# A change to a kernel

A Trainium2 kernel in Tile for eight cores. Each change is traced through the code before it is run; then its result is given, and at the end why.

## The inputs

From the reference program:

~~~python
kernel_name = 'mk_adaln_d1_jaxref_r8_92bda3'
~~~

The reference program's inputs, by name, type and shape, before any split over the cores:

~~~text
L0_attn_x: bfloat16 [4, 1024, 128]
L0_attn_Wq: bfloat16 [128, 128]
L0_attn_Wk: bfloat16 [128, 128]
L0_attn_Wv: bfloat16 [128, 128]
L0_attn_Wo: bfloat16 [128, 128]
L0_ffn_rw1: bfloat16 [128, 128]
L0_ffn_rb1: bfloat16 [128]
L0_ffn_rw2: bfloat16 [128, 8]
L0_ffn_rb2: bfloat16 [8]
L0_ffn_we1: bfloat16 [8, 128, 512]
L0_ffn_be1: bfloat16 [8, 512]
L0_ffn_we2: bfloat16 [8, 512, 128]
L0_ffn_be2: bfloat16 [8, 128]
L0_c: bfloat16 [4, 128]
L0_wmod: bfloat16 [128, 768]
~~~

## The kernel

This version passes the check below. Lines that stand in the diff are not repeated here, as marked.

~~~python
import math
from collections import deque
from contextlib import ExitStack
import numpy as np
import concourse.bass as bass
from concourse import mybir
F32 = mybir.dt.float32
F32R = mybir.dt.float32r
BF = mybir.dt.bfloat16
AF = mybir.ActivationFunctionType
OP = mybir.AluOpType
AX = mybir.AxisListType
PSUM = bass.MemoryType.PSUM
ET = mybir.EngineType
D = 128
NT = 8
NQ = 4
NH = 16
HD = 8
NE = 8
EPS = 1e-5
ORDER = (0, 2, 1, 3)
LEAD = 5
def input_shard_spec():
    b = ("core_a", "core_b")
    return {"L0_attn_x": (b, None, None), "L0_c": (b, None)}
def _rope_table():
    pos = np.arange(1024, dtype=np.float32)
    fr = np.exp(np.arange(0, HD, 2, dtype=np.float32) * np.float32(-math.log(10000.0) / HD)).astype(np.float32)
    ang = (pos[:, None] * fr[None, :]).astype(np.float32)
    return np.concatenate([np.cos(ang), -np.sin(ang)], axis=1).astype(np.float32)
def _const_table():
    t = np.zeros((128, 132), np.float32)
    t[:, 0:128] = np.eye(128)
    r = np.arange(128) // 32
    t[:, 128] = (r % 2 == 0)
    t[:, 129] = (r % 2 == 1)
    t[:, 130] = EPS
    t[:, 131] = -0.5
    return t
def kernel(tc, ins, outs):
    nc = tc.nc
    out = outs[0]
# ... lines 44 to 53 stand in the diff
        pex = es.enter_context(tc.tile_pool(name="pex", bufs=3, space=PSUM))
        pmx = es.enter_context(tc.tile_pool(name="pmx", bufs=2, space=PSUM))
        pms = es.enter_context(tc.tile_pool(name="pms", bufs=1, space=PSUM))
        es.enter_context(tc.manual_schedule(engines={ET.PE, ET.DVE, ET.Activation, ET.Pool}))
        def ex1(shape=(128, 512), dt=F32):
            return pex.tile(list(shape), dt, tag="ex", name="ex")
        def mx2():
# ... lines 61 to 83 stand in the diff
        nc.sync.dma_start(out=rw1b[:], in_=ins["L0_ffn_rw1"][:, :])
        rw2b = cst.tile([128, 8], BF, name="rw2b")
        nc.sync.dma_start(out=rw2b[:], in_=ins["L0_ffn_rw2"][:, :])
        rb2b = cst.tile([1, 8], BF, name="rb2b")
# ... lines 88 to 109 stand in the diff
        nc.gpsimd.memset(ones[:], 1.0)
# ... lines 111 to 220 stand in the diff
        woT = cst.tile([128, 128], BF, name="woT")
        wos = cst.tile([128, 128], BF, name="wos")
        rb1h = cst.tile([128, 1], F32, name="rb1h")
        rw1 = cst.tile([128, 128], F32, name="rw1")
        rw2 = cst.tile([128, 8], F32, name="rw2")
        rb2 = cst.tile([1, 8], F32, name="rb2")
        dg = cst.tile([128, 3, 128], F32, name="dg")
        GB = cst.tile([128, 3, 128], F32, name="GB")
        w2s = cst.tile([128, NE, 4, 128], BF, name="w2s")
        be2s = cst.tile([1, NE, 128], BF, name="be2s")
# ... lines 231 to 250 stand in the diff
            nc.scalar.copy(woT[:], wop[:])
        def gb_rows():
            gp = ex1([128, 384])
            nc.tensor.matmul(gp[:], lhsT=ones[:], rhs=dg[:].rearrange("p a b -> p (a b)"), start=True, stop=True)
            nc.scalar.copy(GB[:].rearrange("p a b -> p (a b)"), gp[:])
        def w2_scale(e):
            nc.gpsimd.tensor_tensor(w2s[:, e], we2[:, e], GB[:, 0, :].unsqueeze(1).to_broadcast([128, 4, 128]), OP.mult)
            if e == NE - 1:
                nc.gpsimd.tensor_tensor(be2s[:], be2b[:], GB[0:1, 0, :].unsqueeze(1).to_broadcast([1, NE, 128]), OP.mult)
        ctx = cst.tile([128, NQ, NH, 8], BF, name="ctx")
        x1 = cst.tile([128, NQ, 128], F32, name="x1")
        h2T = cst.tile([128, 512], F32, name="h2T")
        h2b = cst.tile([128, 512], BF, name="h2b")
# ... lines 264 to 336 stand in the diff
            def mm(e_lo, e_hi):
                if e_lo == 0:
                    d["dn"] = pool([128, 4, 128])
                    dn = d["dn"]
                    nc.tensor.matmul(dn[:].rearrange("p e d -> p (e d)"), lhsT=onesb[:], rhs=be2s[:, 4 * e4:4 * e4 + 4, :].rearrange("p e d -> p (e d)"), start=True, stop=False, skip_group_check=True)
                dn = d["dn"]
                for ei in range(e_lo, e_hi):
                    for b in range(4):
                        nc.tensor.matmul(dn[:, ei, :], lhsT=hS[:, 4 * e4 + ei, b, hsl], rhs=w2s[:, 4 * e4 + ei, b, :], start=False, stop=(b == 3), skip_group_check=True)
            def comb():
                dn = d["dn"]
                for ei in range(4):
                    e = 4 * e4 + ei
                    dst = fin if e == NE - 1 else acc
                    nc.vector.scalar_tensor_tensor(dst[:, qt, :], dn[:, ei, :], wts[:, qt, e:e + 1], acc[:, qt, :], OP.mult, OP.add)
            r = [lambda a=a: mm(a, a + 4 // parts) for a in range(0, 4, 4 // parts)]
            r.append(comb)
# ... lines 354 to 366 stand in the diff
        def s_step():
            i = sst["blk"]
            if i >= 128:
                return
            sst["blk"] += 1
            h, hf = divmod(i, 2)
            u, j = heads[h]
            qt, g = divmod(u, 4)
            if hf == 0:
                sst["mx"] = mx2()
            mx = sst["mx"]
            r = slice(64 * (j // 2), 64 * (j // 2) + 64)
            Q = QE if j % 2 == 0 else QO
            nc.tensor.matmul(mx[:, hf, :], lhsT=Q[r, g, qt * 128:(qt + 1) * 128], rhs=KT[r, g, hf * 512:(hf + 1) * 512], start=True, stop=True)
            if hf == 1:
                nc.vector.tensor_reduce(mrow[:, h:h + 1], mx[:].rearrange("p a k -> p (a k)"), AX.X, OP.max)
                row = 32 * j + 24
                nc.sync.dma_start(out=Q[row:row + 1, g, qt * 128:(qt + 1) * 128], in_=mrow[:, h:h + 1])
        Ps = {}
# ... lines 386 to 404 stand in the diff
            if i0 % 8 == 0:
                cts[u] = ms1([128, 512])
            ct = cts[u][:, 0:36].rearrange("p (a b) -> p a b", a=4)
            keep_warm(cts[u][:, 64:512], i0 % 8 == 0)
            for i in range(i0, i0 + 4):
                h, hf = divmod(i, 2)
                j = heads[h][1]
                P = Ps.pop(i)
                for kt in range(4):
                    nc.tensor.matmul(ct[:, j, :], lhsT=P[:, kt, :], rhs=V[:, 4 * hf + kt, 4 * g + j, :], start=(i % 8 == 0 and kt == 0), stop=(hf == 1 and kt == 3), skip_group_check=True)
            if i0 % 8 == 4:
# ... lines 416 to 430 stand in the diff
            for e in range(NE):
                for b2 in range(2):
                    s_step()
                    ex = ex1([128, 2, 256])
                    for i in range(2):
                        b = 2 * b2 + i
                        nc.tensor.matmul(ex[:, i, :], lhsT=we1[:, e, b * 128:(b + 1) * 128], rhs=h2b[:, 0:256], start=True, stop=True)
# ... lines 438 to 456 stand in the diff
            s_step()
            t_step(i)
# ... lines 459 to 508 stand in the diff
~~~

## The check

Each version is built for the chip and then run in the instruction-level simulator with its race detector on. The run must end, and the outputs must be finite and agree with the reference within bounds. A version can fail by a data race, a semaphore race, a deadlock, NaN or inf, wrong values, a read of memory that it has not written, or a refusal by the build. The simulator fills memory that was never written with NaN and refuses most reads of bytes that still belong to an earlier tile. Tile gives a tile its slot at its first write; tiles of one tag take their slots in the order in which the code first writes them, while other ready work may be reordered; a deadlock over slots is found when the kernel is built. The race detector takes semaphore waits and drains, with what follows from them, as order. Queue order serves between TensorE's matmuls and transposes, except in the row-tile case below; on another engine it does not order a compute instruction's write after an earlier compute instruction's read, whatever the distance. It also counts as data races, when nothing orders them, two engines on one PSUM bank and 32-partition quadrant, reads included; two matmuls from different row tiles of one tiling mode into one bank and quadrant; and two Pool instructions in which different Q7 cores both read or both write the same 16 partitions, the cores being counted from each operand's start partition. A wait on an engine's compute instruction covers its earlier compute instructions. Most reads of SBUF or PSUM bytes last written under another tensor's name are refused, padding included.

## Change 1, to the kernel above

~~~diff
--- before.py
+++ after.py
@@ -44,10 +44,8 @@
     x, c = ins["L0_attn_x"], ins["L0_c"]
     table = nc.inline_tensor(_rope_table(), name="rope_table")
     const_d = nc.inline_tensor(_const_table(), name="const_table")
-    pid = nc.sync.partition_id()
-    half = pid % 2
-    own0 = half * 512
-    oth0 = (1 - half) * 512
+    own0 = (nc.sync.partition_id() % 2) * 512
+    own_t = (nc.vector.partition_id() % 2) * 4
     with ExitStack() as es:
         cst = es.enter_context(tc.sbuf_pool(name="cst", bufs=1))
         wrk = es.enter_context(tc.sbuf_pool(name="wrk", bufs=2))
@@ -61,23 +59,29 @@
             return pmx.tile([128, 2, 512], F32, tag="mx", name="mx")
         def ms1(shape, dt=F32):
             return pms.tile(list(shape), dt, tag="ms", name="ms")
+        def rows(t, n):
+            return t.rearrange("(t p) d -> p t d", p=128)
         xt = cst.tile([128, NT, 128], BF, name="xt")
-        nc.sync.dma_start(out=xt[:, 0:4, :], in_=x[0, bass.ds(own0, 512), :].rearrange("(t p) d -> p t d", p=128))
-        nc.sync.dma_start(out=xt[:, 4:8, :], in_=x[0, bass.ds(oth0, 512), :].rearrange("(t p) d -> p t d", p=128))
-        pack = cst.tile([34, 128], BF, name="pack")
-        nc.scalar.dma_start(out=pack[33:34, :], in_=c[:, :])
-        nc.scalar.dma_start(out=pack[0:32, :], in_=ins["L0_ffn_be1"][:, :].rearrange("e (b h) -> (e b) h", h=128))
-        nc.scalar.dma_start(out=pack[32:33, :], in_=ins["L0_ffn_rb1"][:].rearrange("(o d) -> o d", o=1))
+        wqkv = cst.tile([128, 3, 128], BF, name="wqkv")
+        cb = cst.tile([128, 1], BF, name="cb")
+        nc.scalar.dma_start(out=cb[:], in_=c[:, :].rearrange("o d -> d o"))
+        nc.sync.dma_start(out=xt[:, 0:4, :], in_=rows(x[0, 0:512, :], 4))
+        nc.sync.dma_start(out=xt[:, 4:8, :], in_=rows(x[0, 512:1024, :], 4))
         cf = cst.tile([128, 132], F32, name="cf")
         nc.gpsimd.dma_start(out=cf[:], in_=const_d[:, :])
         wmod = cst.tile([128, 768], BF, name="wmod")
         nc.gpsimd.dma_start(out=wmod[:], in_=ins["L0_wmod"][:, :])
-        wqkv = cst.tile([128, 3, 128], BF, name="wqkv")
-        for i, n in enumerate(("L0_attn_Wq", "L0_attn_Wk", "L0_attn_Wv")):
-            nc.scalar.dma_start(out=wqkv[:, i, :], in_=ins[n][:, :])
+        for i, n in enumerate(("L0_attn_Wk", "L0_attn_Wv", "L0_attn_Wq")):
+            nc.sync.dma_start(out=wqkv[:, i, :], in_=ins[n][:, :])
         tab = cst.tile([128, NT, 8], F32, name="tab")
-        nc.sync.dma_start(out=tab[:, 0:4, :], in_=table[bass.ds(own0, 512), :].rearrange("(t p) d -> p t d", p=128))
-        nc.sync.dma_start(out=tab[:, 4:8, :], in_=table[bass.ds(oth0, 512), :].rearrange("(t p) d -> p t d", p=128))
+        tabq = cst.tile([128, NQ, 8], F32, name="tabq")
+        nc.sync.dma_start(out=tab[:], in_=rows(table[:, :], 8))
+        nc.sync.dma_start(out=tabq[:], in_=rows(table[bass.ds(own0, 512), :], 4))
+        pack = cst.tile([128, 128], BF, name="pack")
+        nc.vector.memset(pack[:], 0.0)
+        xq = cst.tile([128, NQ, 128], BF, name="xq")
+        nc.sync.dma_start(out=pack[0:32, :], in_=ins["L0_ffn_be1"][:, :].rearrange("e (b h) -> (e b) h", h=128))
+        nc.sync.dma_start(out=pack[32:33, :], in_=ins["L0_ffn_rb1"][:].rearrange("(o d) -> o d", o=1))
         wo = cst.tile([128, 128], BF, name="wo")
         nc.sync.dma_start(out=wo[:], in_=ins["L0_attn_Wo"][:, :])
         rw1b = cst.tile([128, 128], BF, name="rw1b")
@@ -88,22 +92,23 @@
         nc.sync.dma_start(out=rb2b[:], in_=ins["L0_ffn_rb2"][:].rearrange("(o d) -> o d", o=1))
         be2b = cst.tile([1, NE, 128], BF, name="be2b")
         nc.sync.dma_start(out=be2b[:], in_=ins["L0_ffn_be2"][:, :].rearrange("(o e) d -> o e d", o=1))
+        nc.sync.dma_start(out=xq[:], in_=rows(x[0, bass.ds(own0, 512), :], 4))
         we1 = cst.tile([128, NE, 512], BF, name="we1")
         we2 = cst.tile([128, NE, 4, 128], BF, name="we2")
-        for e in range(NE):
-            nc.sync.dma_start(out=we2[:, e], in_=ins["L0_ffn_we2"][e].rearrange("(b p) d -> p b d", p=128))
+        for e in range(0, NE, 4):
+            nc.sync.dma_start(out=we2[:, e:e + 4], in_=ins["L0_ffn_we2"][e:e + 4].rearrange("e (b p) d -> p (e b) d", p=128).rearrange("p (e b) d -> p e b d", b=4))
         for e0 in (0, 4):
             nc.sync.dma_start(out=we1[:, e0:e0 + 4, :], in_=ins["L0_ffn_we1"][e0:e0 + 4].rearrange("e d h -> d e h"))
         idf, maskE, maskO, epsc, nhalf = cf[:, 0:128], cf[:, 128:129], cf[:, 129:130], cf[:, 130:131], cf[:, 131:132]
         V = cst.tile([128, NT, NH, 9], BF, name="V")
         KN = cst.tile([128, 4, NT, 4, 32], BF, name="KN")
         QN = cst.tile([128, 4, NQ, 4, 32], BF, name="QN")
-        warm = cst.tile([128, 1], F32, name="warm")
-        nc.vector.memset(warm[:], 0.0)
-        nc.scalar.activation(warm[:], warm[:], AF.Exp)
+        warm = cst.tile([128, 2], F32, name="warm")
+        nc.vector.memset(warm[:], 1.0)
+        nc.scalar.activation(warm[:, 0:1], warm[:, 1:2], AF.Exp)
         for g in range(4):
+            nc.vector.memset(KN[:, g, :, :, 24:32], 0.0)
             nc.vector.memset(KN[:, g, :, :, 24:25], -1.0)
-            nc.vector.memset(KN[:, g, :, :, 25:32], 0.0)
             nc.vector.memset(QN[:, g, :, :, 24:32], 0.0)
         nc.vector.memset(V[:, :, :, 8:9], 1.0)
         ones = cst.tile([128, 128], F32, name="ones")
@@ -111,110 +116,122 @@
         onesb = cst.tile([1, 128], BF, name="onesb")
         nc.gpsimd.memset(onesb[:], 1.0)
         idb = cst.tile([128, 128], BF, name="idb")
-        nc.scalar.copy(idb[:], idf)
-        pk = cst.tile([128, 34], F32, name="pk")
-        pkp = ms1([128, 34], BF)
-        nc.tensor.transpose(pkp[:], pack[:], idb[0:34, 0:34])
-        nc.vector.tensor_copy(pk[:], pkp[:])
-        ccol = pk[:, 33:34]
         sc = cst.tile([128, 2], F32, name="sc")
-        nc.scalar.activation(sc[:, 0:1], ccol, AF.Tanh, scale=0.5)
-        W = cst.tile([128, 256], F32R, name="W")
-        wps = ex1([128, 3, 128], BF)
-        for i in range(3):
-            nc.tensor.transpose(wps[:, i, :], wqkv[:, i, :], idb[:])
+        sch = cst.tile([128, 2], BF, name="sch")
+        nc.scalar.activation(sc[:, 0:1], cb[:], AF.Tanh, scale=0.5)
+        nc.scalar.activation(warm[:, 0:1], warm[:, 1:2], AF.Sqrt)
+        nc.vector.tensor_copy(idb[:], idf)
+        nc.vector.tensor_scalar(sc[:, 0:1], sc[:, 0:1], 1.0, 0.5, OP.add, OP.mult)
+        nc.vector.tensor_tensor(sc[:, 1:2], sc[:, 0:1], cb[:], OP.mult)
         st = cst.tile([128, NT, 6], F32, name="st")
         mv = cst.tile([128, NT, 2], F32, name="mv")
         rs = cst.tile([128, NT], F32, name="rs")
-        rt = cst.tile([128, NT], F32, name="rt")
         def stats(t4):
-            s4 = slice(4 * t4, 4 * t4 + 4)
             for t in range(4 * t4, 4 * t4 + 4):
                 nc.vector.bn_stats(st[:, t, :], xt[:, t, :])
             for t in range(4 * t4, 4 * t4 + 4):
                 nc.vector.bn_aggr(mv[:, t, :], st[:, t, :])
-            nc.gpsimd.tensor_scalar(rt[:, s4], mv[:, s4, 1], EPS, None, OP.add)
-            nc.gpsimd.tensor_tensor(rs[:, s4], rt[:, s4], nhalf.to_broadcast([128, 4]), OP.pow)
+            nc.scalar.activation(rs[:, 4 * t4:4 * t4 + 4], mv[:, 4 * t4:4 * t4 + 4, 1], AF.Sqrt, bias=epsc)
         stats(0)
-        nc.vector.tensor_scalar(sc[:, 0:1], sc[:, 0:1], 1.0, 0.5, OP.add, OP.mult)
-        nc.vector.tensor_tensor(sc[:, 1:2], sc[:, 0:1], ccol, OP.mult)
-        sch = cst.tile([128, 2], BF, name="sch")
         nc.vector.tensor_copy(sch[:, 0:1], sc[:, 1:2])
+        nc.vector.reciprocal(rs[:, 0:4], rs[:, 0:4])
         nc.vector.tensor_tensor(sch[:, 1:2], sc[:, 1:2], sch[:, 0:1], OP.subtract)
         mps = ms1([128, 6])
+        mod = cst.tile([128, 6], F32, name="mod")
+        sa, ca1, sb, cb1 = mod[:, 0:1], mod[:, 1:2], mod[:, 3:4], mod[:, 4:5]
+        W = cst.tile([128, 256], F32R, name="W")
+        hT = cst.tile([128, NT, 128], F32R, name="hT")
+        def make_xh(t):
+            xh = wrk.tile([128, 128], F32, tag="xh", name="xh", bufs=8)
+            nc.vector.tensor_scalar(xh[:], xt[:, t, :], mv[:, t, 0:1], rs[:, t:t + 1], OP.subtract, OP.mult)
+            return xh
+        def transpose_h(t4, xhs):
+            tp = ex1()
+            for t in range(4):
+                nc.tensor.transpose(tp[:, t * 128:(t + 1) * 128], xhs[t][:], idf)
+            nc.scalar.activation(hT[:, 4 * t4:4 * t4 + 4, :].rearrange("p a b -> p (a b)"), tp[:], AF.Identity, bias=sa, scale=ca1)
+        xh0 = [make_xh(t) for t in range(4)]
         for m in range(6):
             for k in range(2):
                 nc.tensor.matmul(mps[:, m:m + 1], lhsT=wmod[:, m * 128:(m + 1) * 128], rhs=sch[:, k:k + 1], start=(k == 0), stop=(k == 1))
-        mod = cst.tile([128, 6], F32, name="mod")
         nc.vector.tensor_copy(mod[:], mps[:])
-        nc.vector.tensor_scalar(mod[:, 1:2], mod[:, 1:2], 1.0, None, OP.add)
-        nc.vector.tensor_scalar(mod[:, 4:5], mod[:, 4:5], 1.0, None, OP.add)
-        sa, ca1, sb, cb1 = mod[:, 0:1], mod[:, 1:2], mod[:, 3:4], mod[:, 4:5]
-        nc.scalar.mul(W[:, 0:64], wps[:, 0, 0::2], 1.0 / math.sqrt(HD))
-        nc.scalar.copy(W[:, 64:128], wps[:, 1, 0::2])
-        nc.scalar.copy(W[:, 128:256], wps[:, 2, :])
-        hT = cst.tile([128, NT, 128], F32R, name="hT")
-        def make_h(t4):
-            tp = ex1()
-            for t in range(4 * t4, 4 * t4 + 4):
-                xh = wrk.tile([128, 128], F32, tag="xh", name="xh", bufs=8)
-                nc.vector.tensor_scalar(xh[:], xt[:, t, :], mv[:, t, 0:1], rs[:, t:t + 1], OP.subtract, OP.mult)
-                nc.tensor.transpose(tp[:, (t % 4) * 128:(t % 4 + 1) * 128], xh[:], idf)
-            nc.scalar.activation(hT[:, 4 * t4:4 * t4 + 4, :].rearrange("p a b -> p (a b)"), tp[:], AF.Identity, bias=sa, scale=ca1)
+        nc.vector.tensor_scalar(mod[:, 1:5:3], mod[:, 1:5:3], 1.0, None, OP.add)
+        transpose_h(0, xh0)
+        stats(1)
+        wps = ex1([128, 3, 128], BF)
+        for i in range(3):
+            nc.tensor.transpose(wps[:, i, :], wqkv[:, i, :], idb[:])
+        nc.scalar.copy(W[:, 0:64], wps[:, 0, 0::2])
+        nc.scalar.copy(W[:, 64:192], wps[:, 1, :])
+        nc.scalar.mul(W[:, 192:256], wps[:, 2, 0::2], 1.0 / math.sqrt(HD))
+        nc.vector.reciprocal(rs[:, 4:8], rs[:, 4:8])
+        xh1 = [make_xh(t) for t in range(4, 8)]
         kr = cst.tile([128, NT, NH, 8], F32, name="kr")
         qr = cst.tile([128, NQ, NH, 8], F32, name="qr")
-        def qkv(t4):
+        def kv(t4):
             pr = mx2()
             prv = pr[:].rearrange("p a (t c) -> p (a t) c", t=2)
             for i in range(4):
-                nc.tensor.matmul(prv[:, i, :], lhsT=hT[:, 4 * t4 + i, :], rhs=W[:], start=True, stop=True)
+                nc.tensor.matmul(prv[:, i, 0:192], lhsT=hT[:, 4 * t4 + i, :], rhs=W[:, 0:192], start=True, stop=True)
             return prv
-        def rope(prv, dst, c0, t4):
-            s4 = slice(4 * t4, 4 * t4 + 4)
-            src = prv[:, :, c0:c0 + 64].rearrange("p t (h i) -> p t h i", i=4)
-            for i, o in ((0, 0), (4, 4)):
-                cs = tab[:, s4, i:i + 4].unsqueeze(2).to_broadcast([128, 4, NH, 4])
-                nc.vector.tensor_tensor(dst[:, s4, :, o:o + 4], src, cs, OP.mult)
+        def rope(src, dst, tb, t0):
+            s4 = slice(t0, t0 + 4)
+            for o in (0, 4):
+                cs = tb[:, s4, o:o + 4].unsqueeze(2).to_broadcast([128, 4, NH, 4])
+                nc.vector.tensor_tensor(dst[:, s4, :, o:o + 4], src.rearrange("p t (h i) -> p t h i", i=4), cs, OP.mult)
         def vcopy(prv, t4):
-            nc.scalar.copy(V[:, 4 * t4:4 * t4 + 4, :, 0:8], prv[:, :, 128:256].rearrange("p t (h i) -> p t h i", i=8))
-        make_h(0)
-        stats(1)
-        p0 = qkv(0)
-        make_h(1)
-        rope(p0, kr, 64, 0)
-        rope(p0, qr, 0, 0)
-        p1 = qkv(1)
-        rope(p1, kr, 64, 1)
+            nc.scalar.copy(V[:, 4 * t4:4 * t4 + 4, :, 0:8], prv[:, :, 64:192].rearrange("p t (h i) -> p t h i", i=8))
+        p0 = kv(0)
+        transpose_h(1, xh1)
+        nc.scalar.activation(warm[:, 0:1], warm[:, 1:2], AF.Exp)
+        rope(p0[:, :, 0:64], kr, tab, 0)
+        hQ = cst.tile([128, NQ, 128], F32R, name="hQ")
+        nc.vector.tensor_copy(hQ[:], hT[:, bass.ds(own_t, 4), :])
+        p1 = kv(1)
+        pq = ex1([128, 4, 64])
+        for i in range(4):
+            nc.tensor.matmul(pq[:, i, :], lhsT=hQ[:, i, :], rhs=W[:, 192:256], start=True, stop=True)
+        rope(p1[:, :, 0:64], kr, tab, 4)
+        rope(pq[:], qr, tabq, 0)
         KT = cst.tile([128, 4, 1024], BF, name="KT")
         QE = cst.tile([128, 4, 512], BF, name="QE")
         QO = cst.tile([128, 4, 512], BF, name="QO")
         def split_a(g):
             hs = slice(4 * g, 4 * g + 4)
+            nc.scalar.copy(KN[:, g, :, :, 0:8], kr[:, :, hs, :])
             nc.scalar.copy(QN[:, g, :, :, 0:8], qr[:, :, hs, :])
-            nc.scalar.copy(KN[:, g, :, :, 0:8], kr[:, :, hs, :])
+            nc.gpsimd.tensor_copy(KN[:, g, :, :, 16:24], kr[:, :, hs, :])
             nc.gpsimd.tensor_copy(QN[:, g, :, :, 8:16], qr[:, :, hs, :])
-            nc.gpsimd.tensor_copy(KN[:, g, :, :, 16:24], kr[:, :, hs, :])
         def split_b(g, eng):
             hs = slice(4 * g, 4 * g + 4)
+            eng.tensor_tensor(KN[:, g, :, :, 8:16], kr[:, :, hs, :], KN[:, g, :, :, 0:8], OP.subtract)
             eng.tensor_tensor(QN[:, g, :, :, 16:24], qr[:, :, hs, :], QN[:, g, :, :, 0:8], OP.subtract)
-            eng.tensor_tensor(KN[:, g, :, :, 8:16], kr[:, :, hs, :], KN[:, g, :, :, 0:8], OP.subtract)
-        def trans_q(g, pool=ms1):
-            qp = pool([128, NQ, 128], BF)
+        def trans_q(g):
+            qp = ex1([128, NQ, 128], BF)
             for t in range(NQ):
                 nc.tensor.transpose(qp[:, t, :], QN[:, g, t].rearrange("p h r -> p (h r)"), idb[:])
             nc.scalar.mul(QE[:, g, :], qp[:].rearrange("p t k -> p (t k)"), maskE)
-            nc.scalar.mul(QO[:, g, :], qp[:].rearrange("p t k -> p (t k)"), maskO)
-        def trans_k(g, pool=ms1):
-            kp = pool([128, NT, 128], BF)
+            if g == 0:
+                nc.vector.tensor_scalar(QO[:, g, :], qp[:].rearrange("p t k -> p (t k)"), maskO, None, OP.mult)
+            else:
+                nc.scalar.mul(QO[:, g, :], qp[:].rearrange("p t k -> p (t k)"), maskO)
+        def trans_k(g):
+            kp = ex1([128, NT, 128], BF)
             for t in range(NT):
                 nc.tensor.transpose(kp[:, t, :], KN[:, g, t].rearrange("p h r -> p (h r)"), idb[:])
-            nc.scalar.copy(KT[:, g, :], kp[:].rearrange("p t k -> p (t k)"))
+            kv_ = kp[:].rearrange("p t k -> p (t k)")
+            if g == 0:
+                nc.vector.tensor_copy(KT[:, g, 0:512], kv_[:, 0:512])
+                nc.scalar.copy(KT[:, g, 512:1024], kv_[:, 512:1024])
+            else:
+                nc.scalar.copy(KT[:, g, :], kv_)
         split_a(0)
         split_b(0, nc.vector)
-        trans_q(0, ex1)
-        trans_k(0, ex1)
-        vcopy(p0, 0)
-        vcopy(p1, 1)
+        trans_k(0)
+        trans_q(0)
+        split_a(1)
+        split_b(1, nc.gpsimd)
+        pk = cst.tile([128, 33], F32, name="pk")
         gm = cst.tile([128, 6], F32, name="gm")
         ga, gb = gm[:, 0:1], gm[:, 1:2]
         gbcb, gbsb = gm[:, 4:5], gm[:, 5:6]
@@ -231,20 +248,25 @@
         be1T = pk[:, 0:32]
         rb1 = pk[:, 32:33]
         def gates():
-            for i, m in ((0, 2), (1, 5)):
-                nc.vector.tensor_scalar(gm[:, 2 + i:3 + i], mod[:, m:m + 1], 0.0, 2.0, OP.is_ge, OP.mult)
-                nc.vector.scalar_tensor_tensor(gm[:, i:i + 1], mod[:, m:m + 1], -1.0, mod[:, m:m + 1], OP.mult, OP.max)
-                nc.vector.tensor_scalar(gm[:, i:i + 1], gm[:, i:i + 1], 0.25, None, OP.max)
-                nc.vector.scalar_tensor_tensor(gm[:, i:i + 1], gm[:, 2 + i:3 + i], -1.0, gm[:, i:i + 1], OP.add, OP.mult)
+            g2, m2 = gm[:, 0:2], mod[:, 2:6:3]
+            nc.vector.tensor_scalar(gm[:, 2:4], m2, 0.0, 2.0, OP.is_ge, OP.mult)
+            nc.vector.scalar_tensor_tensor(g2, m2, -1.0, m2, OP.mult, OP.max)
+            nc.vector.tensor_scalar(g2, g2, 0.25, None, OP.max)
+            nc.vector.scalar_tensor_tensor(g2, gm[:, 2:4], -1.0, g2, OP.add, OP.mult)
             nc.gpsimd.tensor_tensor(gbcb, gb, cb1, OP.mult)
             nc.gpsimd.tensor_tensor(gbsb, gb, sb, OP.mult)
-            nc.gpsimd.tensor_scalar(rb1h[:], rb1, 0.5, None, OP.mult)
             nc.gpsimd.tensor_scalar(wos[:], wo[:], ga, None, OP.mult)
             for i, s in enumerate((gb, gbcb, gbsb)):
                 nc.gpsimd.tensor_scalar(dg[:, i, :], idf, s, None, OP.mult)
             nc.gpsimd.tensor_copy(rw1[:], rw1b[:])
             nc.gpsimd.tensor_scalar(rw2[:], rw2b[:], 0.5, None, OP.mult)
             nc.gpsimd.tensor_copy(rb2[:], rb2b[:])
+        def pk_t():
+            pkp = ex1([128, 33], BF)
+            nc.tensor.transpose(pkp[:], pack[0:33, :], idb[0:33, 0:33])
+            nc.scalar.copy(pk[:], pkp[:])
+            nc.gpsimd.tensor_scalar(rb1h[:], rb1, 0.5, None, OP.mult)
+            nc.gpsimd.memset(pack[32:33, :], 0.0)
         def wo_t():
             wop = ex1([128, 128], BF)
             nc.tensor.transpose(wop[:], wos[:], idb[:])
@@ -264,73 +286,89 @@
         wts = cst.tile([128, NQ, 8], F32, name="wts")
         acc = cst.tile([128, NQ, 128], F32, name="acc")
         fin = cst.tile([128, NQ, 128], BF, name="fin")
-        def post(qt):
+        def post(qt, tail=False):
             q0 = qt * 128
             d = {}
+            veng = nc.vector if tail else nc.scalar
+            def ps(dt=F32):
+                return mx2()[:].rearrange("p a k -> p (a k)")[:, 0:128] if tail else ex1([128, 128])[:]
+            def cp_(dst, src):
+                (nc.vector.tensor_copy if tail else nc.scalar.copy)(dst, src)
             def s1():
-                cp = ex1([128, 128], BF)
-                nc.tensor.transpose(cp[:], ctx[:, qt].rearrange("p h i -> p (h i)"), idb[:])
+                if tail:
+                    cp = pmx.tile([128, 2048], BF, tag="mx", name="mx")[:, 0:128]
+                else:
+                    cp = ex1([128, 128], BF)[:]
+                nc.tensor.transpose(cp, ctx[:, qt].rearrange("p h i -> p (h i)"), idb[:])
                 d["cT"] = wrk.tile([128, 128], BF, tag="cT", name="cT")
-                nc.scalar.copy(d["cT"][:], cp[:])
+                cp_(d["cT"][:], cp)
             def s2():
-                ap_ = ex1([128, 128])
-                nc.tensor.matmul(ap_[:], lhsT=idb[:], rhs=xt[:, qt, :], start=True, stop=False)
-                nc.tensor.matmul(ap_[:], lhsT=d["cT"][:], rhs=woT[:], start=False, stop=True)
-                nc.scalar.copy(x1[:, qt, :], ap_[:])
+                ap_ = ps()
+                nc.tensor.matmul(ap_, lhsT=idb[:], rhs=xq[:, qt, :], start=True, stop=False)
+                nc.tensor.matmul(ap_, lhsT=d["cT"][:], rhs=woT[:], start=False, stop=True)
+                d["x1"] = ap_
+                if not tail:
+                    nc.scalar.copy(x1[:, qt, :], ap_)
+                    d["x1"] = x1[:, qt, :]
             def s2b():
                 st2 = wrk.tile([128, 8], F32, tag="st2", name="st2")
-                nc.vector.bn_stats(st2[:, 0:6], x1[:, qt, :])
+                nc.vector.bn_stats(st2[:, 0:6], d["x1"])
                 nc.vector.bn_aggr(st2[:, 6:8], st2[:, 0:6])
                 r2 = wrk.tile([128, 2], F32, tag="r2", name="r2")
                 nc.gpsimd.tensor_scalar(r2[:, 0:1], st2[:, 7:8], EPS, None, OP.add)
                 nc.gpsimd.tensor_tensor(r2[:, 1:2], r2[:, 0:1], nhalf, OP.pow)
+                if tail:
+                    nc.vector.tensor_copy(x1[:, qt, :], d["x1"])
                 d["st2"], d["r2"] = st2, r2
             def s3a():
                 d["xh2"] = wrk.tile([128, 128], F32, tag="xh2", name="xh2")
                 nc.vector.tensor_scalar(d["xh2"][:], x1[:, qt, :], d["st2"][:, 6:7], d["r2"][:, 1:2], OP.subtract, OP.mult)
             def s3():
-                hp = ex1([128, 128])
-                nc.tensor.transpose(hp[:], d["xh2"][:], idf)
-                nc.scalar.activation(h2T[:, q0:q0 + 128], hp[:], AF.Identity, bias=sb, scale=cb1)
-                nc.gpsimd.tensor_copy(h2b[:, q0:q0 + 128], h2T[:, q0:q0 + 128])
+                hp = ps()
+                nc.tensor.transpose(hp, d["xh2"][:], idf)
+                if tail:
+                    nc.scalar.activation(h2b[:, q0:q0 + 128], hp, AF.Identity, bias=sb, scale=cb1)
+                    nc.vector.tensor_scalar(h2T[:, q0:q0 + 128], hp, cb1, sb, OP.mult, OP.add)
+                else:
+                    nc.scalar.activation(h2T[:, q0:q0 + 128], hp, AF.Identity, bias=sb, scale=cb1)
+                    nc.gpsimd.tensor_copy(h2b[:, q0:q0 + 128], h2T[:, q0:q0 + 128])
                 t1 = wrk.tile([128, 128], F32, tag="t1", name="t1")
                 nc.gpsimd.tensor_tensor(t1[:], d["xh2"][:], GB[:, 1, :], OP.mult)
                 nc.gpsimd.tensor_tensor(acc[:, qt, :], x1[:, qt, :], GB[:, 2, :], OP.add)
                 nc.gpsimd.tensor_tensor(acc[:, qt, :], acc[:, qt, :], t1[:], OP.add)
             def s4():
-                zp = ex1([128, 128])
-                nc.tensor.matmul(zp[:], lhsT=rw1[:], rhs=h2T[:, q0:q0 + 128], start=True, stop=True)
+                zp = ps()
+                nc.tensor.matmul(zp, lhsT=rw1[:], rhs=h2T[:, q0:q0 + 128], start=True, stop=True)
                 th = wrk.tile([128, 128], F32, tag="th", name="th")
-                nc.scalar.activation(th[:], zp[:], AF.Tanh, bias=rb1h[:], scale=0.5)
+                nc.scalar.activation(th[:], zp, AF.Tanh, bias=rb1h[:], scale=0.5)
                 zb = wrk.tile([128, 128], F32, tag="zb", name="zb")
-                nc.scalar.activation(zb[:], zp[:], AF.Identity, bias=rb1)
+                if tail:
+                    nc.vector.tensor_scalar(zb[:], zp, rb1, None, OP.add)
+                else:
+                    nc.scalar.activation(zb[:], zp, AF.Identity, bias=rb1)
                 d["th"], d["zb"] = th, zb
             def s5a():
                 d["sz"] = wrk.tile([128, 128], F32, tag="sz", name="sz")
                 nc.vector.scalar_tensor_tensor(d["sz"][:], d["th"][:], 1.0, d["zb"][:], OP.add, OP.mult)
             def s5():
-                lp = ex1([128, 8])
-                nc.tensor.matmul(lp[:], lhsT=d["sz"][:], rhs=rw2[:], start=True, stop=False)
-                nc.tensor.matmul(lp[:], lhsT=ones[0:1, :], rhs=rb2[:], start=False, stop=True)
+                lp = ps()[:, 0:8]
+                nc.tensor.matmul(lp, lhsT=d["sz"][:], rhs=rw2[:], start=True, stop=False)
+                nc.tensor.matmul(lp, lhsT=ones[0:1, :], rhs=rb2[:], start=False, stop=True)
                 d["lg"] = wrk.tile([128, 8], F32, tag="lg", name="lg")
-                nc.scalar.copy(d["lg"][:], lp[:])
+                cp_(d["lg"][:], lp)
             def s6():
                 lg = d["lg"]
-                tm = wrk.tile([128, 8], F32, tag="tm", name="tm")
-                nc.vector.max(tm[:], lg[:])
-                sh = wrk.tile([128, 8], F32, tag="sh", name="sh")
-                nc.vector.tensor_scalar(sh[:], lg[:], tm[:, 0:1], None, OP.subtract)
-                d["tm"], d["sh"] = tm, sh
+                tm = wrk.tile([128, 10], F32, tag="tm", name="tm")
+                nc.vector.max(tm[:, 0:8], lg[:])
+                nc.vector.tensor_scalar(tm[:, 8:9], tm[:, 0:1], tm[:, 1:2], -0.5, OP.add, OP.mult)
+                d["tm"] = tm
             def s6b():
                 d["ew"] = wrk.tile([128, 8], F32, tag="ew", name="ew")
-                nc.scalar.activation(d["ew"][:], d["sh"][:], AF.Exp)
+                nc.scalar.activation(d["ew"][:], d["lg"][:], AF.Tanh, bias=d["tm"][:, 8:9])
+                d["em"] = wrk.tile([128, 8], F32, tag="em", name="em")
+                nc.vector.tensor_scalar(d["em"][:], d["lg"][:], d["tm"][:, 1:2], 0.5, OP.is_ge, OP.mult)
             def s7():
-                em = wrk.tile([128, 8], F32, tag="em", name="em")
-                sm = wrk.tile([128, 1], F32, tag="sm", name="sm")
-                nc.vector.scalar_tensor_tensor(em[:], d["lg"][:], d["tm"][:, 1:2], d["ew"][:], OP.is_ge, OP.mult, accum_out=sm[:])
-                rsm = wrk.tile([128, 1], F32, tag="rsm", name="rsm")
-                nc.vector.reciprocal(rsm[:], sm[:])
-                nc.vector.tensor_scalar(wts[:, qt, :], em[:], rsm[:], None, OP.mult)
+                nc.vector.scalar_tensor_tensor(wts[:, qt, :], d["ew"][:], 1.0, d["em"][:], OP.add, OP.mult)
             return [s1, s2, s2b, s3a, s3, s4, s5a, s5, s6, s6b, s7]
         def down(hS, hsl, qt, e4, parts=1, pool=ex1):
             d = {}
@@ -354,13 +392,14 @@
             return r
         every = cst.tile([128, NQ, 8, 128], BF, name="every")
         ov = out[:, :, :].rearrange("b (r t p) d -> p t (b r) d", p=128, t=4)
-        def gather(q0, n, eng):
+        def gather(q0, n):
             for qt in range(q0, q0 + n):
                 with tc.collective(replica_groups=[list(range(8))], shared_outs=[every[:, qt]], sems=1) as cc:
                     (recv,) = cc.sems
                     cc.remote_dma_broadcast_einops(every[:, qt], fin[:, qt, :], remote_sem=recv, repeat="R p f -> S p R f")
                     cc.wait_inc(recv, 16, acquire=[every[:, qt]])
-                eng.dma_start(out=ov[:, qt], in_=every[:, qt])
+        def store(qt, eng):
+            eng.dma_start(out=ov[:, qt], in_=every[:, qt])
         heads = [(u, j) for u in range(16) for j in ORDER]
         mrow = cst.tile([128, 64], BF, name="mrow")
         sst = {"blk": 0, "mx": None}
@@ -386,19 +425,31 @@
         cts = {}
         def keep_warm(dst, start):
             nc.tensor.matmul(dst, lhsT=idb[:], rhs=KT[:, 0, 0:448], start=start, stop=True, skip_group_check=True)
-        def t_step(i):
-            h, hf = divmod(i, 2)
+        def t_mm(dst, h, hf, kt):
             u, j = heads[h]
             qt, g = divmod(u, 4)
             r = slice(64 * (j // 2), 64 * (j // 2) + 64)
             Q = QE if j % 2 == 0 else QO
+            k0 = (4 * hf + kt) * 128
+            nc.tensor.matmul(dst, lhsT=KT[r, g, k0:k0 + 128], rhs=Q[r, g, qt * 128:(qt + 1) * 128], start=True, stop=True)
+        def t_step(i):
+            h, hf = divmod(i, 2)
             ex = ex1([128, 4, 128])
             for kt in range(4):
-                k0 = (4 * hf + kt) * 128
-                nc.tensor.matmul(ex[:, kt, :], lhsT=KT[r, g, k0:k0 + 128], rhs=Q[r, g, qt * 128:(qt + 1) * 128], start=True, stop=True)
+                t_mm(ex[:, kt, :], h, hf, kt)
             P = wrk.tile([128, 4, 128], BF, tag="P", name="P", bufs=28)
             nc.scalar.activation(P[:].rearrange("p t q -> p (t q)"), ex[:].rearrange("p t q -> p (t q)"), AF.Exp)
-            Ps[i] = P
+            Ps[i] = P[:]
+        def t_pair(h, hf):
+            ex = mx2()
+            exv = ex[:].rearrange("p a (t q) -> p a t q", q=128)
+            for kt in range(4):
+                for a in range(2):
+                    t_mm(exv[:, a, kt, :], h + a, hf, kt)
+            P = wrk.tile([128, 2, 4, 128], BF, tag="P2", name="P2", bufs=12)
+            nc.scalar.activation(P[:].rearrange("p a t q -> p (a t q)"), ex[:].rearrange("p a t -> p (a t)"), AF.Exp)
+            for a in range(2):
+                Ps[2 * (h + a) + hf] = P[:, a]
         def pv(i0):
             u = i0 // 8
             qt, g = divmod(u, 4)
@@ -416,15 +467,17 @@
                 rl = wrk.tile([128, 4], F32, tag="rl", name="rl")
                 nc.vector.reciprocal(rl[:], ct[:, :, 8])
                 nc.vector.tensor_tensor(ctx[:, qt, 4 * g:4 * g + 4, :], ct[:, :, 0:8], rl[:].unsqueeze(2).to_broadcast([128, 4, 8]), OP.mult)
-        lead = {1: lambda: split_a(1), 2: lambda: split_b(1, nc.gpsimd), 3: lambda: trans_q(1), 4: lambda: trans_k(1),
-                5: lambda: split_a(2), 6: lambda: split_b(2, nc.gpsimd), 7: lambda: gates(), 8: lambda: trans_q(2), 9: lambda: trans_k(2)}
+        lead = {1: lambda: (vcopy(p0, 0), trans_k(1)), 3: lambda: (vcopy(p1, 1), trans_q(1)), 4: lambda: (split_a(2), split_b(2, nc.gpsimd)),
+                6: gates, 7: lambda: trans_k(2), 9: lambda: trans_q(2)}
         for k in range(2 * LEAD):
             s_step()
             if k in lead:
                 lead[k]()
         bg = deque()
-        fg = deque([lambda: split_a(3), lambda: split_b(3, nc.gpsimd), gb_rows, lambda: trans_q(3, ex1), lambda: trans_k(3, ex1), wo_t]
+        fg = deque([lambda: split_a(3), lambda: split_b(3, nc.gpsimd), gb_rows, pk_t, lambda: trans_k(3), lambda: trans_q(3), wo_t]
                    + [lambda e=e: w2_scale(e) for e in range(NE)])
+        def nop():
+            pass
         def moe2():
             hS = cst.tile([128, NE, 4, 256], BF, name="hS")
             q = deque()
@@ -438,19 +491,47 @@
                     for i in range(2):
                         b = 2 * b2 + i
                         nc.scalar.activation(hS[:, e, b, :], ex[:, i, :], AF.Silu, bias=be1T[:, 4 * e + b:4 * e + b + 1])
-                    for _ in range(1 if e < 7 else 2):
+                    for _ in range(2):
                         if q:
                             q.popleft()()
                 if e % 4 == 3:
                     for qt in range(2):
-                        q.extend(down(hS, slice(qt * 128, qt * 128 + 128), qt, e // 4, 4, ms1))
+                        q.extend(down(hS, slice(qt * 128, qt * 128 + 128), qt, e // 4, 4, ms1) + [nop, nop])
             return q
         NS = 128
         pvd = 6
         next_pv = 0
         moe_done = False
         dq = None
-        for i in range(NS):
+        late = False
+        i = 0
+        def run_bg(n=1):
+            for _ in range(n):
+                if bg:
+                    st_ = bg.popleft()
+                    if st_:
+                        st_()
+        def run_pv():
+            nonlocal next_pv
+            pv(next_pv)
+            next_pv += 4
+            if next_pv % 32 == 0 and next_pv < NS:
+                bg.extend([None] + post(next_pv // 32 - 1))
+        while i < NS:
+            if sst["blk"] >= 128 and i % 4 == 0 and not dq:
+                if not late:
+                    late = True
+                    store(0, nc.sync)
+                    store(1, nc.sync)
+                for hf in range(2):
+                    t_pair(i // 2, hf)
+                    if next_pv <= i - 4:
+                        run_pv()
+                    else:
+                        keep_warm(cts[(next_pv - 1) // 8][:, 64:512], False)
+                    run_bg()
+                i += 4
+                continue
             if not moe_done and next_pv >= 72 and next_pv % 8 == 0 and not bg:
                 moe_done = True
                 dq = moe2()
@@ -459,50 +540,62 @@
             if dq:
                 dq.popleft()()
                 if not dq:
-                    gather(0, 2, nc.sync)
+                    gather(0, 2)
             elif i - pvd >= next_pv + 3:
-                pv(next_pv)
-                next_pv += 4
-                if next_pv % 32 == 0:
-                    if next_pv < NS:
-                        bg.extend([None] + post(next_pv // 32 - 1))
+                run_pv()
             elif fg and i < 32:
                 fg.popleft()()
-            elif bg and i % 2 == 0:
-                st_ = bg.popleft()
-                if st_:
-                    st_()
-        while next_pv < NS:
-            pv(next_pv)
-            next_pv += 4
-        tail = post(3)
-        def moe1(qt, stages):
-            hS = cst.tile([128, NE, 4, 128], BF, name="hS%d" % qt)
+            elif i % 2 == 0:
+                run_bg()
+            i += 1
+        while bg:
+            run_bg()
+        hS1 = {qt: cst.tile([128, NE, 4, 128], BF, name="hS%d" % qt) for qt in (2, 3)}
+        def up(qt, e):
+            ex = ex1()
             q0 = qt * 128
-            for e2 in range(4):
-                up = mx2()
-                for i in range(2):
-                    e = 2 * e2 + i
-                    nc.tensor.matmul(up[:, i, :], lhsT=pack[0:32, :], rhs=idb[0:32, 4 * e:4 * e + 4].unsqueeze(2).to_broadcast([32, 4, 128]), start=True, stop=False, skip_group_check=True)
-                    for b in range(4):
-                        nc.tensor.matmul(up[:, i, b * 128:(b + 1) * 128], lhsT=we1[:, e, b * 128:(b + 1) * 128], rhs=h2b[:, q0:q0 + 128], start=False, stop=(b == 3), skip_group_check=True)
-                nc.scalar.activation(hS[:, 2 * e2:2 * e2 + 2].rearrange("p e b t -> p (e b t)"), up[:].rearrange("p a t -> p (a t)"), AF.Silu)
-                if stages:
-                    stages.popleft()()
-                    if stages:
-                        stages.popleft()()
-            for e4 in range(2):
-                for s in down(hS, slice(0, 128), qt, e4):
-                    s()
-            while stages:
-                stages.popleft()()
-        while bg:
-            st_ = bg.popleft()
-            if st_:
-                st_()
-        for s in tail:
-            s()
-        moe1(2, deque())
-        gather(2, 1, nc.sync)
-        moe1(3, deque())
-        gather(3, 1, nc.sync)
+            nc.tensor.matmul(ex[:], lhsT=pack[:], rhs=idb[:, 4 * e:4 * e + 4].unsqueeze(2).to_broadcast([128, 4, 128]), start=True, stop=False, skip_group_check=True)
+            for b in range(4):
+                nc.tensor.matmul(ex[:, b * 128:(b + 1) * 128], lhsT=we1[:, e, b * 128:(b + 1) * 128], rhs=h2b[:, q0:q0 + 128], start=False, stop=(b == 3), skip_group_check=True)
+            nc.scalar.activation(hS1[qt][:, e].rearrange("p b t -> p (b t)"), ex[:], AF.Silu)
+        def dn1(qt, e4):
+            for f in down(hS1[qt], slice(0, 128), qt, e4, 1, ms1 if e4 == 0 else lambda sh: mx2()[:, 0, :].rearrange("p (e d) -> p e d", e=4)):
+                f()
+        while next_pv < NS - 4:
+            run_pv()
+        up(2, 0)
+        up(2, 1)
+        run_pv()
+        s1, s2, s2b, s3a, s3, s4, s5a, s5, s6, s6b, s7 = post(3, True)
+        s1()
+        up(2, 2)
+        s2()
+        s2b()
+        up(2, 3)
+        s3a()
+        up(2, 4)
+        s3()
+        up(2, 5)
+        s4()
+        up(2, 6)
+        s5a()
+        s5()
+        up(2, 7)
+        s6()
+        s6b()
+        dn1(2, 0)
+        s7()
+        up(3, 0)
+        up(3, 1)
+        up(3, 2)
+        dn1(2, 1)
+        gather(2, 1)
+        for e in range(3, 5):
+            up(3, e)
+        dn1(3, 0)
+        for e in range(5, 8):
+            up(3, e)
+        dn1(3, 1)
+        gather(3, 1)
+        store(2, nc.sync)
+        store(3, nc.scalar)
~~~

### Trace

1. Hunks in order.
 - Prologue: `own0` on SP, `own_t` on DVE. Loads: natural-order `xt`/`tab`, own-half `xq`/`tabq`, new `cb`, `pack` [128,128] zeroed, weights ordered K,V,Q, `we2` in two DMAs.
 - Norm: Sqrt on ACT plus a DVE reciprocal. `W` becomes K|V|Q, and q comes from `hQ`.
 - `vcopy` moves into `lead`. `trans_*` use tag ex. `gates` is widened, `pk_t` is new.
 - `post(tail)` uses tag mx, with a tanh router.
 - `gather` and `store` are split. `t_pair` is new (tags mx, P2). The main loop is rewritten, with a new tail `up`/`dn1`.

2. Token order. `xt` and `tab` hold tokens 0..1023, so K and V agree with each other. Q uses `hT[:, bass.ds(own_t, 4), :]`, own_t 0 or 4, so tiles 0..3 or 4..7 of 8: in bounds. `tabq` and `xq` use own0 = 0 or 512, the same half. The residual in `post` now reads `xq`. Consistent.

3. `W` columns. wps0=K, 1=V, 2=Q. W[0:64]=K even columns, [64:192]=V, [192:256]=Q scaled. `kv` writes columns 0:192 of each 256; `rope` reads 0:64 and `vcopy` 64:192. Nothing reads the unwritten 192:256. `pq` is 4x64 fp32, inside one bank.

4. Statistics. `rs` = sqrt(var+eps) with bias `epsc`, then `reciprocal(rs[:, 0:4])` before `make_xh`. stats(1) is followed by the reciprocal of 4:8 before xh1. ACT order is Ident0, sqrt1, W copies, Ident1; Ident1 needs tp1, then xh1, then sqrt1, which is earlier on ACT. No cycle.

5. Does the late `vcopy` deadlock tag mx? It has two slots, held by p0 and p1. s_step at k=0 writes a third tile and waits for p0's readers, of which `vcopy(p0, 0)` comes in lead[1], later in the code. On ACT, only work fed by PE instructions before s_step(0) stands ahead of it: split_a(0), trans_k(0), trans_q(0), split_a(1). So it runs while PE waits. At k=2 the fourth tile needs one free slot: the third tile's, after its reduce at k=1, or p1's, after `vcopy(p1, 1)` from lead[3]; ahead of that copy on ACT is trans_k(1)'s copy, whose transposes are on PE before k=2. PE advances each time.

6. Shared banks. For g=0, `KT` is copied half by DVE and half by ACT out of one bank; `QE`/`QO` likewise, and tail s3 and s4. Each pair lies within one tile, where Tile serialises two engines on one bank. The Trainium skill counts even two reads of one bank as a collision, and that serialising is what separates them.

7. `pack`. DVE memset covers all 128 rows, then the DMAs write 0:33. `pk_t` transposes 33 rows; the odd count zeroes a half-word after the last element, which nobody reads. `up` multiplies `pack[:]` (K=128) by idb columns 4e..4e+3, non-zero only in rows 0..31, giving be1[e,b]. Rows 33..127 are zeros, not NaN. It replaces a K=32 matmul, so that bank sees only the full-row tile.

8. The loop by hand. pv runs at i=9,13,..., so i=1 mod 4. next_pv becomes 64 at i=69; 12 bg entries run on i=70,72,...,92. At i=93 next_pv is 84 (not a multiple of 8) and pv makes it 88. At i=94 moe2 runs with blk 104, adding 16 to give 120. Each `down` gives 4+1+2=7 entries. Fourteen are queued at e=3 and drained by the 16 pops of e=4..7; fourteen more remain, popped at i=94..107. gather(0,2) comes at i=107. blk reaches 128 after i=101; i=104 still has dq. At i=108 `not dq` holds and the stores follow the gathers. Could dq be None there? No: moe2 was at 94.

9. Late trips. i=108: heads 54,55 (j=1,3); pv 88 and 92, next_pv=96, post(2) queued. i=112: pv 96,100. i=116: 104,108. i=120: 112 and 116 (116<=116). i=124: 120, then 124<=120 fails and keep_warm uses cts[15], written at pv(120), with start False on columns 64:512, so bits for 0:36 stay. bg then holds s6, s6b, s7 and is drained. After the loop the tail's `run_pv` does 124. P peaks at 108-88=20 of 28; P2 takes 10 of 12. Every index is written before its pop.

10. Row tiles in `t_pair`. a=0 is rows 0:64 into bank 0, a=1 is rows 64:128 into bank 1. j pairs are (0,2) and (1,3), and i%4==0 makes h even. Two row tiles never share a bank inside the tile; reuse waits for the Exp.

11. Tail. s1's BF tile [128,2048] is 4 KiB, as an mx tile. s2's PSUM x1 is read by bn_stats and the copy in s2b, both DVE. hS1[2] is complete (up(2,7)) before dn1(2,0); wts[3] is written by s7 before dn1(3,*). dn1(3,0) needs e 0..3, and 0..4 are done. dn in ms comes after cts[15]; the other uses half an mx tile. gather(3) follows fin[:,3]. All producers come first.

12. Router. tanh(l-(m1+m2)/2), plus 1, times 0.5 on the top two is the two-way softmax. `mod[:, 2:6:3]` is columns 2,5; `1:5:3` is 1,4. rb1h is written in `pk_t` (fg index 3) before post(0).

13. Group readiness. trans(2) is finished at k=9, g=2 first used at blk 16. trans_q(3) is at i=5, used at blk 24. Both in time.

14. Space: cst about 133 KiB, wrk about 62 with P2's 24, so 195 against 208. PSUM 3+4+1 banks. Legality: the `c` load is 128 two-byte runs, slow but no rule named refuses it. Pool's `memset(pack[32:33])` starts at 32.

15. No fault found. The riskiest accesses are the mx slots held across s_step, closed by the ACT order in step 5, and store(0), closed by the 14-entry count against i=108. Remaining doubt is in builder checks on the two-byte `c` load and the register slice on DVE. The forecast is that it should pass.

Verdict before the run: it passes the check (chance of passing: 77 in 100).

### Result

The version passed the check.

## Why change 1 passed

A near version deadlocked:

~~~text
concourse.bass_interp.DeadlockException: Deadlock detected!
Tile P2_2353 (needed by I-2354, InstActivation from kernel.py::450) is waiting for a slot of tag 'P2' (without tag= or offset=, a tile's tag is its name) of pool 'wrk' (bufs=6); all of that tag's slots are held by P2_2214, P2_2243, P2_2255, P2_2286, P2_2302, P2_2335.
Tile mx_2397 (needed by I-2398, InstMatmult from kernel.py::434) is waiting for a slot of tag 'mx' (without tag= or offset=, a tile's tag is its name) of pool 'pmx' (bufs=2); all of that tag's slots are held by mx_2344, mx_2377.
If the tiles on a line above must be live at the same time, raise bufs= for their tag or give some of them another tag.
[cut]
~~~

From that version to this one:

~~~diff
--- before.py
+++ after.py
@@ -447,5 +447,5 @@
                 for a in range(2):
                     t_mm(exv[:, a, kt, :], h + a, hf, kt)
-            P = wrk.tile([128, 2, 4, 128], BF, tag="P2", name="P2", bufs=6)
+            P = wrk.tile([128, 2, 4, 128], BF, tag="P2", name="P2", bufs=12)
             nc.scalar.activation(P[:].rearrange("p a t q -> p (a t q)"), ex[:].rearrange("p a t -> p (a t)"), AF.Exp)
             for a in range(2):
@@ -526,5 +526,5 @@
                 for hf in range(2):
                     t_pair(i // 2, hf)
-                    if hf == 0 and next_pv <= i - 4:
+                    if next_pv <= i - 4:
                         run_pv()
                     else:
~~~

The tightest place is the new `t_pair` loop. At `i` = 108 `next_pv` is 88, and the P2 tiles hold blocks from 108 on, so none is freed before `pv(108)`. The loop makes ten P2 tiles, two per trip.

In the near version `if hf == 0 and next_pv <= i - 4:` allowed one `pv` per trip: 88, 92, 96, 100, 104. `pv(108)` came only after the loop. With `bufs=6`, the six tiles of `i` = 108, 112 and 116 filled the tag. The seventh, `P2_2353`, waited on ACT in its Exp, I-2354. That Exp reads `mx_2344`: the eight numbers between 2344 and 2353 fit the eight matmuls of one `t_pair`. The Exp of `mx_2377` stands behind it on ACT, so both mx slots stayed held and the matmul I-2398 for `mx_2397` stopped PE. The `pv(108)` matmuls stood behind it on PE.

Here `bufs=12` exceeds ten, so no P2 slot is reused. `if next_pv <= i - 4:` also issues `pv(108)` at `i` = 116, before the seventh tile, and frees two. Either edit alone would likely build; not run.

The deciding rule, that a waiting tile gets a slot only when a holder is released, is shown by the message. The instruction order comes from the code.

On a chip. No chip run of this version is shown, and a pass in the simulator leaves that open.

The trace in hindsight. The forecast was right. Step 9 decided it: `pv` 104 and 108 at i=116, and "P2 takes 10 of 12" recount correctly. So do step 8's `next_pv` of 88 and the 14 pops over `i` = 94 to 107. Step 15 named the mx slots across `s_step` and `store(0)` as riskiest; the near run broke at P2, which step 9 had closed by count without tracing the cycle through ACT and PE. The pass settles for the checker step 15's doubts on the two-byte `c` load and the register slice on DVE, and step 5's late `vcopy`.

To carry over. When a loop gains a new slot tag and its consumers lag by a backlog, count the tiles first written before the first consumer that frees one, in engine order, against `bufs`. Then follow whether the stalled writer also holds slots that this consumer's engine needs first.
